# A change to a kernel

A Trainium2 kernel in raw Bass for eight cores. Each change is traced through the code before it is run; then its result is given, and at the end why.

## The inputs

From the reference program:

~~~python
kernel_name = 'mk_seq_preln_d1_jaxref_4096_3ba95e'
def setup_inputs(seed: int = 0):
    np.random.seed(seed)
    _w = jnp.asarray
    def _L0_attn_setup():
        import jax, jax.numpy as jnp
        import numpy as np
        B, S, H = (1, 2048, 4096)
        NH = 32
        Q_LORA, KV_LORA = (1536, 512)
        QK_NOPE, QK_ROPE = (128, 64)
        Q_HEAD = QK_NOPE + QK_ROPE
        V_HEAD = 128
        key = jax.random.key(seed)
        ks = jax.random.split(key, 12)
        def lin(k, out_d, in_d):
            s = 1.0 / np.sqrt(in_d)
            return jax.random.uniform(k, (out_d, in_d), jnp.float32, -s, s)
        return {'hidden_size': jax.random.normal(ks[0], (B, S, H), jnp.float32), 'Wq_c': lin(ks[1], Q_LORA, H), 'bq_c': jnp.zeros((Q_LORA,), jnp.float32), 'Wq_up': lin(ks[2], NH * Q_HEAD, Q_LORA), 'bq_up': jnp.zeros((NH * Q_HEAD,), jnp.float32), 'Wkv_c': lin(ks[3], KV_LORA + QK_ROPE, H), 'bkv_c': jnp.zeros((KV_LORA + QK_ROPE,), jnp.float32), 'Wkv_up': lin(ks[4], NH * (QK_NOPE + V_HEAD), KV_LORA), 'bkv_up': jnp.zeros((NH * (QK_NOPE + V_HEAD),), jnp.float32), 'Wo': lin(ks[5], H, V_HEAD), 'bo': jnp.zeros((H,), jnp.float32)}
    _L0_attn_in = _L0_attn_setup()
    def _L0_ffn_setup():
        import jax, jax.numpy as jnp
        import numpy as np
        B_, S, D_IN, D_OUT = (4, 2048, 4096, 4096)
        N, RANK, ALPHA = (8, 16, 32)
        SCALE = ALPHA / RANK
        key = jax.random.key(seed)
        kx, ka, kb, kw, kbias = jax.random.split(key, 5)
        x = jax.random.normal(kx, (B_, S, D_IN), dtype=jnp.float32)
        lora_A = jax.random.normal(ka, (N, RANK, D_IN), dtype=jnp.float32) * (1.0 / np.sqrt(D_IN))
        lora_B = jax.random.normal(kb, (N, D_OUT, RANK), dtype=jnp.float32) * (1.0 / np.sqrt(RANK))
        W = jax.random.normal(kw, (D_OUT, D_IN), dtype=jnp.float32) * (1.0 / np.sqrt(D_IN))
        bias = jax.random.normal(kbias, (D_OUT,), dtype=jnp.float32) * 0.01
        lora_weights = jnp.full((N,), 1.0 / N, dtype=jnp.float32)
        return {'x': x, 'lora_A': lora_A, 'lora_B': lora_B, 'W': W, 'bias': bias, 'lora_weights': lora_weights}
    _L0_ffn_in = _L0_ffn_setup()
    _d = {
        "L0_attn_hidden_size": _L0_attn_in["hidden_size"],
        "L0_attn_Wq_c": _L0_attn_in["Wq_c"],
        "L0_attn_bq_c": _L0_attn_in["bq_c"],
        "L0_attn_Wq_up": _L0_attn_in["Wq_up"],
        "L0_attn_bq_up": _L0_attn_in["bq_up"],
        "L0_attn_Wkv_c": _L0_attn_in["Wkv_c"],
        "L0_attn_bkv_c": _L0_attn_in["bkv_c"],
        "L0_attn_Wkv_up": _L0_attn_in["Wkv_up"],
        "L0_attn_bkv_up": _L0_attn_in["bkv_up"],
        "L0_attn_Wo": _L0_attn_in["Wo"],
        "L0_attn_bo": _L0_attn_in["bo"],
        "L0_ffn_lora_A": _L0_ffn_in["lora_A"],
        "L0_ffn_lora_B": _L0_ffn_in["lora_B"],
        "L0_ffn_W": _L0_ffn_in["W"],
        "L0_ffn_bias": _L0_ffn_in["bias"],
        "L0_ffn_lora_weights": _L0_ffn_in["lora_weights"],
    }
    _x0 = _d["L0_attn_hidden_size"]
    _d["L0_attn_hidden_size"] = jax.random.normal(jax.random.fold_in(jax.random.key(seed), 1), (1, 8192, 4096), dtype=_x0.dtype)
    del _x0
    return _d
~~~

## The kernel

This version passes the check below. Parts that the changes do not touch are left out, as marked.

~~~python
import math
import numpy as np
import concourse.bass as bass
import concourse.mybir as mybir
from concourse.bass_utils import run_bass_kernel_spmd
from contextlib import ExitStack
F32 = mybir.dt.float32
BF16 = mybir.dt.bfloat16
AF = mybir.ActivationFunctionType
ALU = mybir.AluOpType
AX = mybir.AxisListType
NCORE = 8
S = 8192
D = 4096
TOK = 1024
NPAIR = 16
NH = 32
NST = 32
QL = 1536
QH = 192
NOPE = 128
VH = 128
ISQ = 1.0 / math.sqrt(QH)
EPS = 1e-5
NTB = 16
FORDER = (4, 0, 1, 2, 3)
ST_SUM1 = 2
ST_SUM0 = 18
ST_NEGC = 24
ST_Q = (3, 5, 7, 11, 13, 15)
def build_nc():
    nc = bass.Bass("TRN2", target_bir_lowering=False)
    d_xT = nc.dram_tensor("xT_til", [NTB, 128, 32 * 512], F32, kind="ExternalInput")
    d_wqc = nc.dram_tensor("wqc_til", [4, 128, 32 * 384], F32, kind="ExternalInput")
    d_bqc = nc.dram_tensor("bqc_t", [128, 12], F32, kind="ExternalInput")
    d_wqup = nc.dram_tensor("wqup_til", [128, NPAIR, 12 * 384], F32, kind="ExternalInput")
    d_bqup = nc.dram_tensor("bqup_t", [128, 48], F32, kind="ExternalInput")
    d_wkvc = nc.dram_tensor("wkvc_til", [128, 32 * 576], F32, kind="ExternalInput")
    d_bkvc = nc.dram_tensor("bkvc_t", [128, 5], F32, kind="ExternalInput")
    d_wkK = nc.dram_tensor("wkK_til", [128, NH, 4 * 128], F32, kind="ExternalInput")
    d_bkK = nc.dram_tensor("bkupK_t", [128, 32], F32, kind="ExternalInput")
    d_wkV = nc.dram_tensor("wkV_til", [128, NH, 4 * 128], F32, kind="ExternalInput")
    d_bkV = nc.dram_tensor("bkvV_cols", [128, 32], F32, kind="ExternalInput")
    d_woT = nc.dram_tensor("woT", [VH, D], F32, kind="ExternalInput")
    d_bo = nc.dram_tensor("bo_t", [128, 32], F32, kind="ExternalInput")
    d_wfT = nc.dram_tensor("wffn_til", [32, 128, 32 * 128], F32, kind="ExternalInput")
    d_fb = nc.dram_tensor("ffnb_t", [128, 32], F32, kind="ExternalInput")
    d_laT = nc.dram_tensor("loraA_til", [128, 32 * 128], F32, kind="ExternalInput")
    d_lbT = nc.dram_tensor("loraBT", [128, D], F32, kind="ExternalInput")
    d_lw = nc.dram_tensor("lwrep", [128, 1], F32, kind="ExternalInput")
    d_ones = nc.dram_tensor("ones_row", [1, 128], F32, kind="ExternalInput")
    d_qcF = nc.dram_tensor("qcF_dram", [2, 128, 12 * 512], BF16)
    d_out = nc.dram_tensor("outT_c", [D, TOK], F32, kind="ExternalOutput")
    with ExitStack() as ctx:
        E = ctx.enter_context
        def sb(name, shape, dt=F32):
            return E(nc.sbuf_tensor(name, shape, dt))
        def sem(name):
            return E(nc.semaphore(name))
        sb_ones = sb("sb_ones", [1, 128])
        sb_bqc = sb("sb_bqc", [128, 12])
        sb_bqup = sb("sb_bqup", [128, 48])
        sb_bkvc = sb("sb_bkvc", [128, 5])
        sb_bkK = sb("sb_bkK", [128, 32])
        sb_bkV = sb("sb_bkV", [128, 32])
        sb_lw = sb("sb_lw", [128, 1])
        sb_coef = sb("sb_coef", [128, 1])
        sb_bvsum = sb("sb_bvsum", [128, 1])
        sb_invd = sb("sb_invd", [128, 128])
        sb_neg1 = sb("sb_neg1", [128, 1], BF16)
        sb_esq = sb("sb_esq", [128, 512])
        sb_nws = sb("sb_nws", [128, 5])
        sb_nwq = sb("sb_nwq", [128, 12])
        sb_invd_bf = sb("sb_invd_bf", [128, 128], BF16)
        sb_bo = sb("sb_bo", [128, 32])
# ... lines 76 to 87 left out
        AR_N = 51456
        OS_BASE = AR_N - 1536
        arena = sb("arena", [128, AR_N])
        class Carver:
            def __init__(self, base=0, limit=AR_N):
                self.off = base
                self.limit = limit
            def take(self, nfree, dtype):
                ef32 = nfree if dtype == F32 else (nfree + 1) // 2
                ef32 = (ef32 + 15) & ~15
                assert self.off + ef32 <= self.limit
                ap = arena[:, self.off:self.off + ef32]
                self.off += ef32
                if dtype == BF16:
                    ap = ap.bitcast(BF16)[:, 0:nfree]
                return ap
        ps = E(nc.psum_tensor("ps", [128, 4096], F32))
        def bank(b):
            return ps[:, b * 512:(b + 1) * 512]
        B = Carver()
        b_kvn = [B.take(S, BF16) for _ in range(4)]
        b_rope = B.take(S // 2, BF16)
        AB = B.off
        A = Carver(AB)
# ... lines 112 to 121 left out
        def a_wq(buf, dc):
            o = 2048 + 3072 * buf + (dc % 8) * 384
            return b_kvn[dc // 8][:, o:o + 384]
        B = Carver(a_x0, a_x0 + 4 * 2048)
        b_qch = B.take(12 * 512, BF16).rearrange("p (c f) -> p c f", c=12)
        b_wqup = B.take(12 * 384, BF16).rearrange("p (c f) -> p c f", c=12)
        b_Qn = [B.take(TOK, BF16) for _ in range(2)]
        b_Qr = [B.take(TOK, BF16) for _ in range(2)]
        b_wkK = [B.take(4 * 128, BF16).rearrange("p (c f) -> p c f", c=4)]
        b_wkV = [B.take(4 * 128, BF16).rearrange("p (c f) -> p c f", c=4)]
        B = Carver(AB, a_x0)
        b_K = [B.take(S, BF16) for _ in range(2)]
        b_Qn.append(B.take(TOK, BF16))
        b_Qr.append(B.take(TOK, BF16))
        B = Carver(a_x0 + 4 * 2048, OS_BASE)
        b_V = [B.take(S, BF16) for _ in range(2)]
# ... lines 138 to 145 left out
        C = Carver(0, 16384)
# ... lines 147 to 149 left out
        C = Carver(AB, AB + 4096)
        c_wf = [C.take(32 * 128, BF16).rearrange("p (c f) -> p c f", c=32) for _ in range(2)]
        C = Carver(a_x0, a_x0 + 3072 + 2304)
        c_xE = [C.take(TOK, F32) for _ in range(3)]
        c_woT = C.take(D, BF16)
        C = Carver(a_x0 + 8192, a_x0 + 8192 + 4096)
        c_xV = [C.take(TOK, F32) for _ in range(4)]
        C = Carver(a_x0 + 8192, a_x0 + 8192 + 4096)
        c_wf += [C.take(32 * 128, BF16).rearrange("p (c f) -> p c f", c=32) for _ in range(2)]
        C = Carver(16384, AB)
        c_lb = C.take(D, BF16)
        C = Carver(AB + 4096, a_x0)
        c_x2b = [C.take(TOK, BF16) for _ in range(8)]
        C = Carver(a_x0 + 3072 + 2304, a_x0 + 8192)
        c_m = C.take(TOK, F32)
        c_rs = C.take(TOK, F32)
        C = Carver(a_x0 + 8192 + 4096, OS_BASE)
# ... lines 167 to 174 left out
        def c_xT(i):
            return c_xV[i] if i < 4 else c_xE[i - 4] if i < 7 else c_ring[(i - 7) % 6]
        s_const = sem("s_const")
        s_xc = [sem(f"s_xc{i}") for i in range(8)]
# ... lines 179 to 182 left out
        s_qch = [sem("s_qch0"), sem("s_qch1")]
        s_qdup = sem("s_qdup")
        s_wkK = [sem("s_wkK0"), sem("s_wkK1")]
        s_wkV = [sem("s_wkV0"), sem("s_wkV1")]
# ... lines 187 to 216 left out
        nc_mm = sem("nc_mm")
        sc_mm = sem("sc_mm")
        pv_mm = sem("pv_mm")
        sum_mm = sem("sum_mm")
# ... lines 221 to 228 left out
        v_bvsum = sem("v_bvsum")
        q_ev = sem("q_ev")
        up_ev = sem("up_ev")
        os_zero = sem("os_zero")
        rope_mx = sem("rope_mx")
# ... lines 234 to 242 left out
        p_exp = sem("p_exp")
# ... lines 244 to 267 left out
        def kv_bank(tb, k):
            f = FORDER[k]
            return bank(f if f < 4 else 4 + 3 * (tb % 2))
        def ev_kv(tb, k):
            return (tb * 5 if tb < 2 else 24 + tb * 5) + k + 1
        def ev_q(j):
            return 10 + j + 1
        def xc(tb, c):
            n = tb * 4 + c
            return n % 8, 16 * (n // 8 + 1)
        def wait_phase_a(e):
            e.wait_ge(ev_fin, ev_kv(NTB - 1, 4))
            e.wait_ge(kv_mm, 5 * NTB)
            e.wait_ge(rope_lo, NTB)
            for i in range(2):
                e.wait_ge(s_rdup[i], 16 * NTB // 2)
            for i in range(2):
                e.wait_ge(s_qcst[i], 16 * 12)
        def wait_phase_b(e):
            e.wait_ge(os_bf, 1)
            e.wait_ge(pv_mm, NH * NST)
            e.wait_ge(p_exp, NH * NST * 2)
            e.wait_ge(up_ev, NH * 32)
        def wait_block_14(e):
            e.wait_ge(kv_mm, 5 * 15)
            e.wait_ge(sq_add, 16 * 15)
        def qev(p, g):
            return 8 * p + 4 * (g // 3) + (1, 2, 4)[g % 3]
        def up_bank(u):
            return bank(u % 4) if u < 32 else bank(6)
# ... lines 298 to 307 left out
        def wait_bank8(e, use):
            i = order8.index(use)
            if i == 0:
                return
            last = order8[i - 1]
            if last[0] == "q":
                e.wait_ge(q_ev, qev(last[1], last[2]))
            elif last[0] == "negc":
                e.wait_ge(negc, last[1] + 1)
            else:
                e.wait_ge(rcp, last[1] + 1)
        def sync_prog(y):
            for dst, src in [(sb_bo, d_bo), (sb_fb, d_fb), (sb_ones, d_ones), (sb_bqc, d_bqc),
# ... lines 321 to 323 left out
            def dup_rope(tb):
                y.wait_ge(ev_fin, ev_kv(tb, 0))
                y.dma_start(out=b_rope[64:128, tb * 256:tb * 256 + 256], in_=a_rst[tb % 2][0:64, :]).then_inc(s_rdup[tb % 2], 16)
            dup_rope(0)
            dup_rope(1)
# ... lines 329 to 333 left out
            for tb in range(2, NTB - 1):
                dup_rope(tb)
            def load_qch(p, half):
                y.dma_start(out=b_qch, in_=bass.AP(d_qcF, half * (128 * 12 * 512),
                                                   [[12 * 512, 128], [512, 12], [1, 512]])).then_inc(s_qch[half], 16)
            def dup_q_rope(p, half):
                y.wait_ge(q_ev, qev(p, 3 * half + 2))
                cols = slice(half * 512, half * 512 + 512)
                q0, q1 = b_Qr[2 * p % 3], b_Qr[(2 * p + 1) % 3]
                y.dma_start(out=q0[64:128, cols], in_=q0[0:64, cols]).then_inc(s_qdup, 16)
                y.dma_start(out=q1[0:64, cols], in_=q1[64:128, cols]).then_inc(s_qdup, 16)
            wait_block_14(y)
            for i in range(2):
# ... lines 347 to 357 left out
            def load_xT(i):
                slot = i if i < 7 else 7 + (i - 7) % 6
                y.dma_start(out=c_xT(i).rearrange("p (a b) -> p a b", a=2),
                            in_=bass.AP(d_xT, (i % 32) * 512, [[32 * 512, 128], [128 * 32 * 512, 2], [1, 512]])
                            ).then_inc(s_xT[slot], 16)
            y.wait_ge(pv_mm, NST * (NH - 1))
            y.wait_ge(q_mm, 6 * NPAIR)
            y.wait_ge(up_mm, 32 * NH)
            for i in range(13):
                load_xT(i)
            for i in range(13, 64):
                if i - 6 < 32:
                    y.wait_ge(x2_ev, i - 6 + 1)
                else:
                    y.wait_ge(fr_ev, 2 * (i - 6 - 32 + 1))
                load_xT(i)
            for i in range(4):
                y.wait_ge(s_out[i], 16 * 16)
        def gpsimd_prog(g):
            g.memset(a_w[:, :, 576:577], 1.0).then_inc(w1_set, 1)
            def load_x(n):
                g.dma_start(out=a_x[n % 8].rearrange("p c f -> p (c f)"),
                            in_=bass.AP(d_xT, (n // 4) * (128 * 32 * 512) + (n % 4) * 4096, [[32 * 512, 128], [1, 4096]])
                            ).then_inc(s_xc[n % 8], 16)
            def load_wq(pas):
                for l in range(4):
                    o = 2048 + 3072 * (pas % 2)
                    g.dma_start(out=b_kvn[l][:, o:o + 3072],
                                in_=bass.AP(d_wqc, pas * (128 * 32 * 384) + l * 3072, [[32 * 384, 128], [1, 3072]])
                                ).then_inc(s_wqc[pas % 2], 16)
# ... lines 388 to 398 left out
            for n in range(8, 4 * NTB):
# ... lines 400 to 402 left out
                elif m // 4 < 2:
                    g.wait_ge(qc_mm, 21 + 3 * (m // 4))
                else:
                    g.wait_ge(kv_mm, (m // 4 + 1) * 5)
                load_x(n)
            def load_wk(h):
                g.dma_start(out=b_wkK[h % 2], in_=bass.AP(d_wkK, h * 512, [[NH * 512, 128], [128, 4], [1, 128]])).then_inc(s_wkK[h % 2], 16)
                g.dma_start(out=b_wkV[h % 2], in_=bass.AP(d_wkV, h * 512, [[NH * 512, 128], [128, 4], [1, 128]])).then_inc(s_wkV[h % 2], 16)
            def load_wqup(p):
                g.dma_start(out=b_wqup, in_=bass.AP(d_wqup, p * (12 * 384), [[NPAIR * 12 * 384, 128], [384, 12], [1, 384]])).then_inc(s_wqup, 16)
# ... lines 413 to 416 left out
            for h in range(NH):
# ... lines 418 to 427 left out
                g.tensor_reduce(sb_km[:, :], sb_kmax[:, :], AX.C, ALU.max).then_inc(g_k, 1)
                if h % 2 == 0 and h // 2 + 1 < NPAIR:
                    g.wait_ge(q_mm, 6 * (h // 2 + 1))
                    load_wqup(h // 2 + 1)
            def load_wf(o):
                g.dma_start(out=c_wf[o % 4].rearrange("p c f -> p (c f)"),
                            in_=bass.AP(d_wfT, o * (128 * 32 * 128), [[32 * 128, 128], [1, 32 * 128]])).then_inc(s_wf[o % 4], 16)
            g.wait_ge(q_mm, 6 * NPAIR)
            g.wait_ge(up_mm, 32 * NH)
            g.wait_ge(sc_mm, 2 * NST * (NH - 1))
            g.dma_start(out=c_woT, in_=d_woT.ap()).then_inc(s_wo, 16)
            g.dma_start(out=c_la.rearrange("p c f -> p (c f)"), in_=d_laT.ap()).then_inc(s_la, 16)
            load_wf(0)
            load_wf(1)
            g.wait_ge(sc_mm, 2 * NST * NH)
            g.dma_start(out=c_lb, in_=d_lbT.ap()).then_inc(s_lb, 16)
            g.wait_ge(x2_ev, 4)
# ... lines 445 to 449 left out
        def scalar_prog(s):
            def squares(tb, i0, i1):
                for i in range(i0, i1):
                    slot, val = xc(tb, i // 4)
                    if i % 4 == 0:
                        s.wait_ge(s_xc[slot], val)
                    if i >= 2:
                        s.wait_ge(sq_add, tb * 16 + max(i - 2, 1))
                    elif tb > 0:
                        s.wait_ge(sq_add, (tb - 1) * 16 + 14 + i)
                    d = i % 4
                    s.activation(a_sq[i % 2], a_x[slot][:, 2 * d:2 * d + 2, :].rearrange("p c f -> p (c f)"),
                                 AF.Square).then_inc(sq_rdy, 1)
            def copy_row(tb):
                s.wait_ge(kv_mm, tb * 5 + 1)
                if tb >= 2:
                    s.wait_ge(ev1, ev_kv(tb - 2, 4) if tb >= 4 else ev_q(23))
                s.copy(a_m[tb % 2][64:65, :], kv_bank(tb, 0)[64:65, :]).then_inc(row_cp, 1)
            def copy_mean(tb):
                s.wait_ge(sb_mm, tb + 1)
                if tb >= 2:
                    s.wait_ge(ev2, ev_kv(tb - 2, 4) if tb >= 4 else ev_q(23))
                s.activation(a_rs[tb % 2], bank(5), AF.Square).then_inc(m2_cp1, 1)
                s.copy(a_m[tb % 2], bank(5)).then_inc(m_cp, 1)
            def root_rs(tb):
                s.wait_ge(var_r, tb + 1)
                s.activation(a_rs[tb % 2], a_rs[tb % 2], AF.Sqrt).then_inc(std_r, 1)
            def finish_kv(tb, k):
                f = FORDER[k]
                n = ev_kv(tb, k)
                s.wait_ge(ev2, n)
                cols = slice(tb * 512, tb * 512 + 512)
                if f == 4:
                    t = a_t[(n - 1) % 2][0:64, :].rearrange("p (j e k) -> p j e k", e=2, k=128)
                    s.activation(b_rope[0:64, tb * 256:tb * 256 + 256].rearrange("p (j k) -> p j k", k=128), t[:, :, 0, :],
                                 AF.Identity, bias=sb_bkvc[0:64, 4:5]).then_inc(rope_lo, 1)
                    if tb >= 2:
                        s.wait_ge(s_rdup[tb % 2], 16 * (tb // 2))
                    s.activation(a_rst[tb % 2][0:64, :].rearrange("p (j k) -> p j k", k=128), t[:, :, 1, :],
                                 AF.Identity, bias=sb_bkvc[0:64, 4:5]).then_inc(ev_fin, 1)
                else:
                    s.activation(b_kvn[f][:, cols], a_t[(n - 1) % 2], AF.Identity,
                                 bias=sb_bkvc[:, f:f + 1]).then_inc(ev_fin, 1)
            def finish_q(j):
                n = ev_q(j)
                fg = (j // 6) * 3 + j % 3
                s.wait_ge(ev2, n)
                if j >= 2:
                    s.wait_ge(s_qcst[j % 2], 16 * (j // 2))
                s.activation(a_qcst[j % 2], a_t[(n - 1) % 2], AF.Identity, bias=sb_bqc[:, fg:fg + 1]).then_inc(ev_fin, 1)
# ... lines 500 to 502 left out
            for tb in range(NTB):
                ahead = tb != 1 and tb < NTB - 1
                if ahead:
                    squares(tb + 1, 0, 4)
                copy_mean(tb)
                root_rs(tb)
                if ahead:
                    squares(tb + 1, 4, 6)
                finish_kv(tb, 0)
                finish_kv(tb, 1)
                if ahead:
                    squares(tb + 1, 6, 10)
                finish_kv(tb, 2)
                if ahead:
                    squares(tb + 1, 10, 14)
                finish_kv(tb, 3)
                if ahead:
                    squares(tb + 1, 14, 16)
                    copy_row(tb + 1)
                finish_kv(tb, 4)
                if tb == 1:
                    for j in range(24):
                        finish_q(j)
                    squares(2, 0, 16)
                    copy_row(2)
            wait_phase_a(s)
            def evict_up(u):
                h, i = u // 32, u % 32
                s.wait_ge(up_mm, u + 1)
                if i < 16:
                    if i == 0 and h >= 2:
                        s.wait_ge(sc_mm, 2 * NST * (h - 1))
                    s.activation(b_K[h % 2][:, i * 512:i * 512 + 512], up_bank(u), AF.Identity,
                                 bias=sb_bkK[:, h:h + 1]).then_inc(up_ev, 1)
                else:
                    if i == 16 and h >= 2:
                        s.wait_ge(pv_mm, NST * (h - 1))
                    s.copy(b_V[h % 2][:, (i - 16) * 512:(i - 16) * 512 + 512], up_bank(u)).then_inc(up_ev, 1)
            for u in range(32):
                evict_up(u)
            for h in range(NH):
                s.wait_ge(negc, h + 1)
                for st in range(NST):
                    n = h * NST + st
                    if n >= 3:
                        s.wait_ge(pv_mm, n - 2)
                        s.wait_ge(p_add, n - 2)
                    for half in range(2):
                        s.wait_ge(sc_mm, 2 * n + half + 1)
                        s.activation(b_P[n % 3][:, half * 1024:half * 1024 + 1024], ps[:, half * 1024:half * 1024 + 1024],
                                     AF.Exp, bias=sb_negc_col[:, h % 2:h % 2 + 1]).then_inc(p_exp, 1)
                    if h + 1 < NH:
                        evict_up((h + 1) * 32 + st)
            wait_phase_b(s)
            for dc in range(32):
                s.wait_ge(x2_ev, dc + 1)
                if dc >= 2:
                    s.wait_ge(sq2_add, max(dc - 2, 1))
                s.activation(c_sq[dc % 2], c_x2b[dc], AF.Square).then_inc(sq2_rdy, 1)
            s.wait_ge(mean_mm, 1)
            s.copy(c_m, ps[:, 0:1024]).then_inc(m2_cp, 1)
            s.wait_ge(var2, 1)
            s.activation(c_rs, c_rs, AF.Sqrt).then_inc(std2, 1)
            for i in range(64):
                s.wait_ge(fo, i + 1)
                s.dma_start(out=d_out[(i // 2) * 128:(i // 2) * 128 + 128, (i % 2) * 512:(i % 2) * 512 + 512],
                            in_=c_outs[i % 4]).then_inc(s_out[i % 4], 16)
        def vector_prog(v):
            v.wait_ge(s_const, 16 * 9)
            v.tensor_scalar(sb_coef[:, :], sb_lw[:, :], scalar1=2.0, scalar2=None, op0=ALU.mult).then_inc(v_coef, 1)
            v.reduce_sum(sb_bvsum[:, :], sb_bkV[:, :], AX.X).then_inc(v_bvsum, 1)
            v.memset(sb_invd[:, :], 1.0 / D).then_inc(a_set, 1)
            v.memset(sb_neg1[:, :], -1.0).then_inc(a_set, 1)
            v.memset(sb_onef[:, :], 1.0).then_inc(a_set, 1)
            v.memset(sb_invd_bf[:, :], 1.0 / D).then_inc(a_set, 1)
            v.tensor_tensor(sb_bres[:, :], sb_bo[:, :], sb_fb[:, :], ALU.add).then_inc(bres, 1)
            def add_squares(tb, i0, i1):
                for i in range(max(i0, 1), i1):
                    v.wait_ge(sq_rdy, tb * 16 + i + 1)
                    if i == 1:
                        if tb > 0:
                            v.wait_ge(sq_add, tb * 16)
                        v.tensor_tensor(a_acc, a_sq[0], a_sq[1], ALU.add).then_inc(sq_add, 1)
                    else:
                        v.wait_ge(sq_add, tb * 16 + i - 1)
                        v.tensor_tensor(a_acc, a_acc, a_sq[i % 2], ALU.add).then_inc(sq_add, 1)
                if i1 == 16:
                    v.wait_ge(sq_add, tb * 16 + 15)
                    if tb > 0:
                        v.wait_ge(eq_mm, tb)
                    v.tensor_tensor(sb_esq[:, :], a_acc[:, 0:512], a_acc[:, 512:1024], ALU.add).then_inc(sq_add, 1)
            def scales(tb):
                rs = a_rs[tb % 2]
                v.wait_ge(m2_cp1, tb + 1)
                v.wait_ge(eq_mm, tb + 1)
                v.scalar_tensor_tensor(rs, bank(6), EPS, rs, op0=ALU.add, op1=ALU.subtract).then_inc(var_r, 1)
                v.wait_ge(std_r, tb + 1)
                v.reciprocal(rs, rs).then_inc(rs_r, 1)
            def evict(n, rows, bk, nws, tb):
                t = a_t[(n - 1) % 2][0:rows, :]
                if n > 2:
                    v.wait_ge(ev_fin, n - 2)
                v.wait_ge(rs_r, tb + 1)
                v.wait_ge(m_cp, tb + 1)
                v.scalar_tensor_tensor(t, a_m[tb % 2][0:rows, :], nws, bk, op0=ALU.mult, op1=ALU.add).then_inc(ev1, 1)
                v.wait_ge(ev1, n)
                v.tensor_tensor(t, t, a_rs[tb % 2][0:rows, :], ALU.mult).then_inc(ev2, 1)
            def evict_kv(tb, k):
                f = FORDER[k]
                rows = 128 if f < 4 else 64
                v.wait_ge(kv_mm, tb * 5 + k + 1)
                v.wait_ge(nws_ev, 2)
                evict(ev_kv(tb, k), rows, kv_bank(tb, k)[0:rows, :], sb_nws[0:rows, f:f + 1], tb)
# ... lines 616 to 619 left out
            for tb in range(NTB):
                ahead = tb != 1 and tb < NTB - 1
                if ahead:
                    add_squares(tb + 1, 0, 4)
# ... lines 624 to 647 left out
            def evict_q(p, g):
                half, qch = g // 3, g % 3
                cols = slice(half * 512, half * 512 + 512)
                v.wait_ge(q_mm, 6 * p + g + 1)
                if p > 0:
                    v.wait_ge(q_max, p)
                if qch < 2:
                    h = 2 * p + qch
                    if h >= 3:
                        v.wait_ge(sc_mm, 2 * NST * (h - 2))
                    parts = [(b_Qn[h % 3], slice(0, 128))]
                else:
                    parts = [(b_Qr[2 * p % 3], slice(0, 64)), (b_Qr[(2 * p + 1) % 3], slice(64, 128))]
                    if p > 0:
                        v.wait_ge(sc_mm, 2 * NST * (2 * p - 1))
                n = qev(p, g) - len(parts)
                for i, (q, r) in enumerate(parts):
                    v.tensor_scalar(q[r, cols], bank(7)[r, :], scalar1=sb_bqup[r, 3 * p + qch:3 * p + qch + 1], scalar2=ISQ,
                                    op0=ALU.add, op1=ALU.mult).then_inc(q_ev, 1)
                for i, (q, r) in enumerate(parts):
                    v.wait_ge(q_ev, n + i + 1)
                    v.tensor_reduce(sb_qmx[r, g:g + 1], q[r, cols], AX.X, ALU.max, apply_absolute_value=True).then_inc(q_gmax, 1)
            def pair_max(p):
                v.wait_ge(q_gmax, 8 * p + 8)
                if p > 0:
                    v.wait_ge(g_q, p)
                v.tensor_reduce(sb_qmax[:, :], sb_qmx[:, :], AX.X, ALU.max).then_inc(q_max, 1)
            def k_tile_max(h, i):
                v.wait_ge(up_ev, 32 * h + i + 1)
                if h > 0:
                    v.wait_ge(k_max, h)
                v.tensor_reduce(sb_kmx[:, i:i + 1], b_K[h % 2][:, i * 512:i * 512 + 512], AX.X, ALU.max,
                                apply_absolute_value=True).then_inc(k_tmax, 1)
            def head_max(h):
                v.wait_ge(k_tmax, 16 * h + 16)
                v.wait_ge(rope_mx, 1)
                if h > 0:
                    v.wait_ge(g_k, h)
                v.tensor_reduce(sb_kmax[:, :], sb_kmx[:, :], AX.X, ALU.max).then_inc(k_max, 1)
            def bound(h):
                v.wait_ge(g_q, h // 2 + 1)
                v.wait_ge(g_k, h + 1)
                if h > 0:
                    v.wait_ge(nc_mm, h)
                v.tensor_tensor(sb_cqk[:, :], sb_qm[:, :], sb_km[:, :], ALU.mult).then_inc(cqk1, 1)
                v.wait_ge(cqk1, h + 1)
                v.tensor_scalar(sb_cqk[:, :], sb_cqk[:, :], scalar1=-float(QH), scalar2=-45.0,
                                op0=ALU.mult, op1=ALU.max).then_inc(cqk2, 1)
            def shift(h):
                v.wait_ge(nc_mm, h + 1)
                if h >= 2:
                    v.wait_ge(p_exp, 2 * NST * (h - 1))
                v.tensor_copy(sb_negc_col[:, h % 2:h % 2 + 1], bank(7)[:, 0:1]).then_inc(negc, 1)
            def epilogue(e):
                v.wait_ge(sum_mm, e + 1)
                v.reciprocal(b_fold, bank(7)).then_inc(rcp, 1)
                v.wait_ge(rcp, e + 1)
                v.wait_ge(pv_mm, 16 * (e + 1))
                v.tensor_tensor(b_fold, bank(4 + e % 2), b_fold, ALU.mult).then_inc(o_mul, 1)
                v.wait_ge(o_mul, e + 1)
                v.wait_ge(os_zero, 1)
                o = b_osum[:, (e % 2) * 512:(e % 2) * 512 + 512]
                if e > 1:
                    v.wait_ge(o_add, e - 1)
                v.tensor_tensor(o, o, b_fold, ALU.add).then_inc(o_add, 1)
            def row_sums(n):
                e, i = n // 16, n % 16
                pa, pb = b_P[n % 3][:, 0:1024], b_P[n % 3][:, 1024:2048]
                v.wait_ge(p_exp, 2 * n + 2)
                if i == 0:
                    if e > 0:
                        v.wait_ge(fold, e)
                    v.tensor_tensor(b_acc, pa, pb, ALU.add).then_inc(p_add, 1)
                else:
                    if i > 1:
                        v.wait_ge(acc_add, 15 * e + i - 1)
# ... lines 724 to 731 left out
            for g in range(3):
                evict_q(0, g)
            v.tensor_reduce(sb_kmx[:, 16:17], b_rope, AX.X, ALU.max, apply_absolute_value=True).then_inc(rope_mx, 1)
            for i in range(16):
                k_tile_max(0, i)
# ... lines 737 to 742 left out
            for h in range(NH):
                for st in range(NST):
                    row_sums(h * NST + st)
                    if h + 1 < NH and 1 <= st <= 16:
                        k_tile_max(h + 1, st - 1)
                    if st == ST_SUM1 and h > 0:
                        epilogue(2 * h - 1)
                    if st in ST_Q and h % 2 == 1 and h + 1 < NH:
                        evict_q((h + 1) // 2, ST_Q.index(st))
                    if st == ST_SUM0:
                        epilogue(2 * h)
                    if h + 1 < NH:
                        if st == 17:
                            head_max(h + 1)
                            if h % 2 == 1:
                                pair_max((h + 1) // 2)
                        if st == 20:
                            bound(h + 1)
                        if st == ST_NEGC:
                            shift(h + 1)
            epilogue(2 * NH - 1)
# ... lines 764 to 769 left out
            def add_squares2(dc):
                v.wait_ge(sq2_rdy, dc + 1)
                if dc == 1:
                    v.tensor_tensor(c_acc, c_sq[0], c_sq[1], ALU.add).then_inc(sq2_add, 1)
                else:
                    v.wait_ge(sq2_add, dc - 1)
                    v.tensor_tensor(c_acc, c_acc, c_sq[dc % 2], ALU.add).then_inc(sq2_add, 1)
            for dc in range(32):
                v.wait_ge(op_mm, dc + 1)
                v.wait_ge(s_xT[dc if dc < 7 else 7 + (dc - 7) % 6], 16 if dc < 7 else 16 * ((dc - 7) // 6 + 1))
                v.scalar_tensor_tensor(c_x2b[dc], ps[:, 3072:4096], sb_bo[:, dc:dc + 1], c_xT(dc),
                                       op0=ALU.add, op1=ALU.add).then_inc(x2_ev, 1)
# ... lines 782 to 789 left out
            def copy_sums(n):
                v.wait_ge(nw_mm, n + 1)
                v.tensor_copy(sb_nwf[:, n:n + 1], bank(7)[:, n:n + 1]).then_inc(nw_ev, 1)
# ... lines 793 to 801 left out
            for o in range(32):
                copy_sums(o + 1)
                for j in range(2):
                    n = 2 * o + j
                    half = slice(j * 512, j * 512 + 512)
                    if n >= 2:
                        v.wait_ge(fo, n - 1)
                    v.wait_ge(fr_mm, n + 1)
                    v.wait_ge(bres, 1)
                    v.wait_ge(s_xT[7 + (25 + o) % 6], 16 * ((25 + o) // 6 + 1))
                    v.scalar_tensor_tensor(c_t2[j], bank(6), sb_bres[:, o:o + 1], c_xT(32 + o)[:, half],
                                           op0=ALU.add, op1=ALU.add).then_inc(fr_ev, 1)
                    v.wait_ge(ff_mm, n + 1)
                    v.wait_ge(nw_ev, o + 2)
                    v.scalar_tensor_tensor(c_t1[j], c_m[:, half], sb_nwf[:, o + 1:o + 2], bank((2 * o + 4) % 6 + j),
                                           op0=ALU.mult, op1=ALU.add).then_inc(ff_a, 1)
                    v.wait_ge(ff_a, n + 1)
                    v.wait_ge(rs2, 1)
                    v.tensor_tensor(c_t1[j], c_t1[j], c_rs[:, half], ALU.mult).then_inc(ff_b, 1)
                    v.wait_ge(ff_b, n + 1)
                    v.wait_ge(fr_ev, n + 1)
# ... lines 823 to 825 left out
        def tensor_prog(t):
            def kv_chunk(tb, k, c):
                f = FORDER[k]
                rows = 128 if f < 4 else 65
                slot, val = xc(tb, c)
                if c == 0 and f == 4:
                    if tb == 1:
                        t.wait_ge(nws_ev, 2)
                    elif tb == 2:
                        t.wait_ge(nws_ev, 14)
                    elif tb > 2:
                        t.wait_ge(ev1, ev_kv(tb - 2, 0))
                elif c == 0 and tb > 0:
                    t.wait_ge(ev1, ev_q(20 + f) if tb == 2 else ev_kv(tb - 1, k))
                if k == 0:
                    t.wait_ge(s_xc[slot], val)
                    if tb == 0:
                        t.wait_ge(s_wkvc[c], 16)
                for d in range(8):
                    dc = c * 8 + d
                    mm = t.matmul(kv_bank(tb, k)[0:rows, :], a_w[:, dc, f * 128:f * 128 + rows], a_x[slot][:, d, :],
                                  start=(dc == 0), stop=(dc == 31))
                if c == 3:
                    mm.then_inc(kv_mm, 1)
                elif k == 4 and tb >= 2:
                    mm.then_inc(x_rd, 1)
            def kv_block(tb, k):
                for c in range(4):
                    kv_chunk(tb, k, c)
            def statistics(tb):
                t.wait_ge(row_cp, tb + 1)
                if tb > 0:
                    t.wait_ge(m_cp, tb)
                    t.wait_ge(m2_cp1, tb)
                t.matmul(bank(5), sb_invd[64:65, :], a_m[tb % 2][64:65, :], start=True, stop=True).then_inc(sb_mm, 1)
                t.wait_ge(sq_add, (tb + 1) * 16)
                if tb > 0:
                    t.wait_ge(var_r, tb)
                t.matmul(bank(6), sb_invd[:, :], sb_esq[:, :], start=True, stop=True).then_inc(eq_mm, 1)
            def weight_sums(bk, col, rows, chunks):
                for dc in range(32):
                    mm = t.matmul(bk[0:rows, col:col + 1], chunks(dc), sb_neg1[:, :], start=(dc == 0), stop=(dc == 31))
                return mm
            t.wait_ge(s_const, 16 * 9)
            t.wait_ge(a_set, 4)
# ... lines 871 to 874 left out
            for f in range(5):
                rows = 128 if f < 4 else 64
                mm = weight_sums(bank(7), f, rows, lambda dc: a_w[:, dc, f * 128:f * 128 + rows])
            mm.then_inc(nws_mm, 1)
            statistics(0)
            for tb in range(1, NTB):
# ... lines 881 to 885 left out
                if tb == 1:
                    for j in range(24):
# ... lines 888 to 891 left out
                        if qtb == 0:
                            t.wait_ge(nws_ev, 2 + fg)
                            weight_sums(bank(4), 8 + fg, 128, lambda dc: a_wq(pas % 2, dc)[:, fi * 128:fi * 128 + 128]).then_inc(nws_mm, 1)
                        t.wait_ge(ev1, ev_kv(1, j + 1) if j < 4 else ev_q(j - 4))
                        for dc in range(32):
                            mm = t.matmul(bank(j % 4), a_wq(pas % 2, dc)[:, fi * 128:fi * 128 + 128],
                                          a_x[qtb * 4 + dc // 8][:, dc % 8, :], start=(dc == 0), stop=(dc == 31))
                            if pas == 3 and fi == 2 and dc in (7, 15, 23):
                                mm.then_inc(x_rd, 1)
                        mm.then_inc(qc_mm, 1)
            def q_group(p, g):
                half, qch = g // 3, g % 3
                if qch == 0:
                    t.wait_ge(s_qch[half], 16 * (p + 1))
                t.wait_ge(s_wqup, 16 * (p + 1))
                wait_bank8(t, ("q", p, g))
                for ql in range(12):
                    mm = t.matmul(bank(7), b_wqup[:, ql, qch * 128:qch * 128 + 128], b_qch[:, ql, :],
                                  start=(ql == 0), stop=(ql == 11))
                mm.then_inc(q_mm, 1)
            def up_tile(u):
                h, i = u // 32, u % 32
                if i == 0:
                    t.wait_ge(s_wkK[h % 2], 16 * (h // 2 + 1))
                if i == 16:
                    t.wait_ge(s_wkV[h % 2], 16 * (h // 2 + 1))
                if u >= 32:
                    t.wait_ge(up_ev, u)
                elif u >= 4:
                    t.wait_ge(up_ev, u - 3)
                bk = up_bank(u)
                if i < 16:
                    for lat in range(4):
                        mm = t.matmul(bk, b_wkK[h % 2][:, lat, :], b_kvn[lat][:, i * 512:i * 512 + 512],
                                      start=(lat == 0), stop=(lat == 3))
                else:
                    for c in range(4):
                        k = (i - 16) * 512 + c * 128
                        for lat in range(4):
                            mm = t.matmul(bk[:, c * 128:c * 128 + 128], b_kvn[lat][:, k:k + 128], b_wkV[h % 2][:, lat, :],
                                          start=(lat == 0), stop=(lat == 3))
                mm.then_inc(up_mm, 1)
            def shift_mm(h):
                t.wait_ge(cqk2, h + 1)
                wait_bank8(t, ("negc", h))
                t.matmul(bank(7)[:, 0:1], sb_ones[:, :], sb_cqk[:, :], start=True, stop=True).then_inc(nc_mm, 1)
            def sums_mm(e):
                t.wait_ge(fold, e + 1)
                wait_bank8(t, ("sum", e))
                t.matmul(bank(7), sb_onef[:, :], b_fold, start=True, stop=True).then_inc(sum_mm, 1)
            def scores(n):
                h, st = n // NST, n % NST
                qb, i = st // 16, st % 16
                if st == 0:
                    t.wait_ge(up_ev, 32 * (h + 1))
                    t.wait_ge(q_ev, 8 * (h // 2 + 1))
                    t.wait_ge(s_qdup, 64 * (h // 2 + 1))
                q = slice(qb * 512, qb * 512 + 512)
                qn, qr, kk = b_Qn[h % 3][:, q], b_Qr[h % 3], b_K[h % 2]
                for j in range(4):
                    if n > 0 and j % 2 == 0:
                        t.wait_ge(p_exp, 2 * n - 1 + j // 2)
                    t.matmul(bank(j), kk[:, (4 * i + j) * 128:(4 * i + j) * 128 + 128], qn, start=True, stop=False)
                for j in range(2):
                    kp = slice((2 * i + j) * 128, (2 * i + j) * 128 + 128)
                    t.matmul(bank(2 * j), b_rope[0:64, kp], qr[0:64, q], start=False, stop=True, tile_position=(0, 0))
                    t.matmul(bank(2 * j + 1), b_rope[64:128, kp], qr[64:128, q], start=False, stop=True,
                             tile_position=(64, 0)).then_inc(sc_mm, 1)
            def values(n):
                h, st = n // NST, n % NST
                e, i = n // 16, st % 16
                if i == 0 and e >= 2:
                    t.wait_ge(o_mul, e - 1)
                t.wait_ge(p_exp, 2 * n + 2)
                for j in range(4):
                    mm = t.matmul(bank(4 + e % 2), b_V[h % 2][:, (4 * i + j) * 128:(4 * i + j) * 128 + 128],
                                  b_P[n % 3][:, j * 512:j * 512 + 512], start=(i == 0 and j == 0), stop=(i == 15 and j == 3))
                mm.then_inc(pv_mm, 1)
            t.wait_ge(ev1, ev_kv(NTB - 1, 0))
            for g in range(3):
                q_group(0, g)
            wait_phase_a(t)
            for u in range(16):
                up_tile(u)
            for g in range(3, 6):
                q_group(0, g)
            for u in range(16, 32):
                up_tile(u)
            shift_mm(0)
            for h in range(NH):
                for st in range(NST):
                    n = h * NST + st
                    scores(n)
                    if n > 0:
                        values(n - 1)
                    if h + 1 < NH:
                        up_tile((h + 1) * 32 + st)
                    if st == ST_SUM1 and h > 0:
                        sums_mm(2 * h - 1)
                    if st in ST_Q and h % 2 == 1 and h + 1 < NH:
                        q_group((h + 1) // 2, ST_Q.index(st))
                    if st == ST_SUM0:
                        sums_mm(2 * h)
                    if st == ST_NEGC and h + 1 < NH:
                        shift_mm(h + 1)
            values(NH * NST - 1)
            sums_mm(2 * NH - 1)
            wait_phase_b(t)
            def attention_out(dc):
                if dc > 0:
                    t.wait_ge(x2_ev, dc)
                for j in range(2):
                    mm = t.matmul(bank(6 + j), c_woT[:, dc * 128:dc * 128 + 128], b_osbf[:, j * 512:j * 512 + 512],
                                  start=True, stop=True)
                mm.then_inc(op_mm, 1)
            def use_x2(dc):
                t.wait_ge(x2_ev, dc + 1)
                for b, w, done in ((0, sb_invd_bf[:, :], mean_mm), (2, c_la[:, dc, :], la_mm), (4, c_wf[0][:, dc, :], None)):
                    for j in range(2):
                        mm = t.matmul(bank(b + j), w, c_x2b[dc][:, j * 512:j * 512 + 512], start=(dc == 0),
                                      stop=(dc == 31 and b < 4))
                    if dc == 31 and b < 4:
                        mm.then_inc(done, 1)
            t.wait_ge(s_wo, 16)
            attention_out(0)
            t.wait_ge(s_la, 16)
            t.wait_ge(s_wf[0], 16)
            for dc in range(1, 32):
                attention_out(dc)
                use_x2(dc - 1)
            use_x2(31)
            t.wait_ge(sq2_add, 31)
            for j in range(2):
                mm = t.matmul(bank(6 + j), sb_invd[:, :], c_acc[:, j * 512:j * 512 + 512], start=True, stop=True)
            mm.then_inc(eq2_mm, 1)
            def row_sums(n):
                if n == 0:
                    t.wait_ge(var2, 1)
                else:
                    t.wait_ge(nw_ev, n)
                for dc in range(32):
                    w = c_la[:, dc, :] if n == 0 else c_wf[(n - 1) % 4][:, dc, :]
                    mm = t.matmul(bank(7)[:, n:n + 1], w, sb_neg1[:, :], start=(dc == 0), stop=(dc == 31))
                mm.then_inc(nw_mm, 1)
            def residual(o, j):
                n = 2 * o + j
                if n > 0:
                    t.wait_ge(fr_ev, n)
                else:
                    t.wait_ge(var2, 1)
                t.matmul(bank(6), c_woT[:, o * 128:o * 128 + 128], b_osbf[:, j * 512:j * 512 + 512],
                         start=True, stop=True).then_inc(fr_mm, 1)
            def ffn(o):
                b = (2 * o + 4) % 6
# ... lines 1046 to 1050 left out
                for j in range(2):
                    if o >= 3:
                        t.wait_ge(ff_a, 2 * (o - 3) + j + 1)
                    for dc in range(32):
                        mm = t.matmul(bank(b + j), c_wf[o % 4][:, dc, :], c_x2b[dc][:, j * 512:j * 512 + 512],
                                      start=(dc == 0), stop=False)
                    if j == 0 and o > 1:
                        residual(o - 2, 1)
                    if j == 0 and o == 1:
                        row_sums(1)
                row_sums(o + 1)
            def lora(o):
                b = (2 * o + 4) % 6
                for j in range(2):
                    t.matmul(bank(b + j), c_lb[:, o * 128:o * 128 + 128], c_hT[:, j * 512:j * 512 + 512],
                             start=False, stop=True).then_inc(ff_mm, 1)
            row_sums(0)
            ffn(1)
# ... lines 1069 to 1072 left out
            for o in range(32):
                residual(o, 0)
                if o + 2 < 32:
                    ffn(o + 2)
                    lora(o + 2)
                else:
                    residual(o, 1)
        with nc.Block() as block:
# ... lines 1081 to 1086 left out
def _stage(inputs):
    g = lambda k: np.asarray(inputs[k], np.float32)
    X = g("L0_attn_hidden_size").reshape(S, D)
# ... lines 1090 to 1104 left out
    C = np.ascontiguousarray
    PERM, KPERM, VPERM = [], [], []
# ... lines 1107 to 1143 left out
    XT = X.reshape(NTB, 512, 32, 128).transpose(0, 3, 2, 1).reshape(NTB, 128, 32 * 512)
# ... lines 1145 to 1150 left out
def kernel(**inputs):
    in_maps = _stage(inputs)
    nc = build_nc()
    res = run_bass_kernel_spmd(nc, in_maps, core_ids=list(range(NCORE)))
    out = np.concatenate([np.asarray(res.results[c]["outT_c"]).T for c in range(NCORE)], axis=0)
    return out.reshape(1, S, D).astype(np.float32)
~~~

## The check

Each version is built for the chip and then run in the instruction-level simulator with its race detector on. The run must end, and the outputs must be finite and agree with the reference within bounds. A version can fail by a data race, a semaphore race, a deadlock, NaN or inf, wrong values, a read of memory that it has not written, or a refusal by the build. The simulator fills memory that was never written with NaN and refuses most reads of bytes that still belong to an earlier tile.

## Change 1, to the kernel above

~~~diff
--- before.py
+++ after.py
@@ -27,7 +27,7 @@
 ST_SUM1 = 2
 ST_SUM0 = 18
 ST_NEGC = 24
-ST_Q = (3, 5, 7, 11, 13, 15)
+ST_Q = (5, 7, 9, 11, 13, 15)
 def build_nc():
     nc = bass.Bass("TRN2", target_bir_lowering=False)
     d_xT = nc.dram_tensor("xT_til", [NTB, 128, 32 * 512], F32, kind="ExternalInput")
@@ -551,8 +551,8 @@
                         s.wait_ge(sc_mm, 2 * n + half + 1)
                         s.activation(b_P[n % 3][:, half * 1024:half * 1024 + 1024], ps[:, half * 1024:half * 1024 + 1024],
                                      AF.Exp, bias=sb_negc_col[:, h % 2:h % 2 + 1]).then_inc(p_exp, 1)
-                    if h + 1 < NH:
-                        evict_up((h + 1) * 32 + st)
+                        if half == 0 and 0 < n <= 32 * (NH - 1):
+                            evict_up(31 + n)
             wait_phase_b(s)
             for dc in range(32):
                 s.wait_ge(x2_ev, dc + 1)
@@ -939,27 +939,40 @@
                 t.wait_ge(fold, e + 1)
                 wait_bank8(t, ("sum", e))
                 t.matmul(bank(7), sb_onef[:, :], b_fold, start=True, stop=True).then_inc(sum_mm, 1)
-            def scores(n):
+            def rope_half(n, half):
                 h, st = n // NST, n % NST
                 qb, i = st // 16, st % 16
-                if st == 0:
-                    t.wait_ge(up_ev, 32 * (h + 1))
-                    t.wait_ge(q_ev, 8 * (h // 2 + 1))
-                    t.wait_ge(s_qdup, 64 * (h // 2 + 1))
-                q = slice(qb * 512, qb * 512 + 512)
-                qn, qr, kk = b_Qn[h % 3][:, q], b_Qr[h % 3], b_K[h % 2]
-                for j in range(4):
-                    if n > 0 and j % 2 == 0:
-                        t.wait_ge(p_exp, 2 * n - 1 + j // 2)
-                    t.matmul(bank(j), kk[:, (4 * i + j) * 128:(4 * i + j) * 128 + 128], qn, start=True, stop=False)
-                for j in range(2):
-                    kp = slice((2 * i + j) * 128, (2 * i + j) * 128 + 128)
-                    t.matmul(bank(2 * j), b_rope[0:64, kp], qr[0:64, q], start=False, stop=True, tile_position=(0, 0))
-                    t.matmul(bank(2 * j + 1), b_rope[64:128, kp], qr[64:128, q], start=False, stop=True,
-                             tile_position=(64, 0)).then_inc(sc_mm, 1)
+                if half == 0:
+                    if st == 0:
+                        t.wait_ge(up_ev, 32 * h + 16)
+                        t.wait_ge(q_ev, 8 * (h // 2 + 1))
+                        t.wait_ge(s_qdup, 64 * (h // 2 + 1))
+                    if n > 0:
+                        t.wait_ge(p_exp, 2 * n - 1)
+                qr, q = b_Qr[h % 3], slice(qb * 512, qb * 512 + 512)
+                kp = slice((2 * i + half) * 128, (2 * i + half) * 128 + 128)
+                t.matmul(bank(2 * half), b_rope[0:64, kp], qr[0:64, q], start=(half == 0), stop=(half == 1),
+                         tile_position=(0, 0))
+                mm = t.matmul(bank(2 * half + 1), b_rope[64:128, kp], qr[64:128, q], start=(half == 0), stop=(half == 1),
+                              tile_position=(64, 0))
+                if half == 1:
+                    mm.then_inc(sc_mm, 1)
+            def nope_half(n, half):
+                h, st = n // NST, n % NST
+                qb, i = st // 16, st % 16
+                if half == 1 and n > 0:
+                    t.wait_ge(p_exp, 2 * n)
+                qn, kk = b_Qn[h % 3][:, qb * 512:qb * 512 + 512], b_K[h % 2]
+                for j in (2 * half, 2 * half + 1):
+                    mm = t.matmul(bank(j), kk[:, (4 * i + j) * 128:(4 * i + j) * 128 + 128], qn,
+                                  start=(half == 1), stop=(half == 0))
+                if half == 0:
+                    mm.then_inc(sc_mm, 1)
             def values(n):
                 h, st = n // NST, n % NST
                 e, i = n // 16, st % 16
+                if st == 0:
+                    t.wait_ge(up_ev, 32 * (h + 1))
                 if i == 0 and e >= 2:
                     t.wait_ge(o_mul, e - 1)
                 t.wait_ge(p_exp, 2 * n + 2)
@@ -978,14 +991,20 @@
             for u in range(16, 32):
                 up_tile(u)
             shift_mm(0)
+            last = NH * NST - 1
+            rope_half(0, 0)
+            nope_half(0, 0)
+            nope_half(0, 1)
             for h in range(NH):
                 for st in range(NST):
                     n = h * NST + st
-                    scores(n)
-                    if n > 0:
-                        values(n - 1)
+                    rope_half(n, 1)
+                    if n < last:
+                        rope_half(n + 1, 0)
+                        nope_half(n + 1, 0)
                     if h + 1 < NH:
                         up_tile((h + 1) * 32 + st)
+                    values(n)
                     if st == ST_SUM1 and h > 0:
                         sums_mm(2 * h - 1)
                     if st in ST_Q and h % 2 == 1 and h + 1 < NH:
@@ -994,7 +1013,8 @@
                         sums_mm(2 * h)
                     if st == ST_NEGC and h + 1 < NH:
                         shift_mm(h + 1)
-            values(NH * NST - 1)
+                    if n < last:
+                        nope_half(n + 1, 1)
             sums_mm(2 * NH - 1)
             wait_phase_b(t)
             def attention_out(dc):
~~~

### Trace

1. The diff, in order.
 - `ST_Q` becomes (5, 7, 9, 11, 13, 15): the steps at which `q_group` and `evict_q` use bank 7.
 - Scalar: `evict_up(31 + n)` moves between the two Exp halves; it reads bank 6, writes `b_K`/`b_V` and increments `up_ev`.
 - Tensor: `scores` is split into `rope_half` and `nope_half`. Banks 0-1 take rope first, banks 2-3 take nope first. The head-start wait on `up_ev` falls from `32 * (h + 1)` to `32 * h + 16`.
 - `values` gains the wait `up_ev >= 32 * (h + 1)` at st 0.
 - The loop is rotated: a preamble of three calls, then rope(n,1), rope(n+1,0), nope(n+1,0), up_tile, values(n), bank-7 work, nope(n+1,1).

2. `ST_Q`. At odd h, tensor and vector both call group index 0..5 at steps 5..15. Sums at 2 come before and sums at 18 after, so the printed uses stay in one order on both engines. Most of the lines building `order8` are left out, so its contents cannot be checked. `pair_max` at st 17 still follows the last `evict_q` at 15.

3. Eviction count. The condition `0 < n <= 32 * (NH - 1)` gives n = 1..992, hence u = 32..1023. With 32 early ones that is 1024, which matches `up_ev >= NH * 32` in `wait_phase_b`. At n=1, `evict_up(32)` waits `up_mm >= 33`, and up_tile(32) is issued in tensor iteration 0. At n=992, u=1023 needs up_tile(1023), issued in iteration 991. No miss.

4. Can the new order deadlock? Tensor iteration n issues up_tile(n+32), which waits `up_ev >= n+32`, reached by `evict_up(31+n)`. That eviction follows Exp(n,0), which needs `sc_mm >= 2n+1` from nope(n,0). For n=1: nope(1,0) is issued in iteration 0, so sc_mm reaches 3, Exp(1,0) runs, evict_up(32) runs, and up_tile(33) passes at `up_ev >= 33`. `values(n)` waits `p_exp >= 2n+2`, which needs rope(n,1), issued at the top of the same iteration. At n=992, `values` needs up_ev 1024, met after Exp(992,0). `k_tile_max(h+1, st-1)` needs tile 31+n, evicted in scalar step n. No cycle is visible.

5. `sc_mm` numbering. nope(0,0) gives 1, rope(0,1) gives 2, nope(1,0) gives 3, rope(1,1) gives 4. In general nope(n,0) gives 2n+1 and rope(n,1) gives 2n+2, as the Exp waits expect. The last, rope(1023,1), gives 2048 = 2·32·32.

6. Accumulation flags. Banks 0-1: rope has `start=(half == 0)` True, then nope has `start=(half == 1)` False and stop True. Banks 2-3: nope has start True, then rope has start False and stop True. Each bank therefore has one opening matmul and one adding matmul. Does the second row tile share a bank with the first? Within a rope call the (0,0) tile goes to bank 2·half and the (64,0) tile to 2·half+1, so no. The Trainium skill's TensorE page says matmuls start and end in program order; its PSUM page warns about different row tiles in one bank, and these are in different banks.

7. Steady-state bank reuse. rope(n+1,0) overwrites banks 0-1 after `p_exp >= 2n+1`, which is Exp(n,0). nope(n+1,1) overwrites banks 2-3 after `p_exp >= 2n+2`, which is Exp(n,1). For n=500 these are 1001 and 1002. Closed for n > 0.

8. First trip, n = 0: who last used banks 0-3? `up_bank(u)` is `bank(u % 4) if u < 32`, so up tiles 28, 29, 30, 31 are written to banks 0, 1, 2, 3 and read out by scalar:
 `s.copy(b_V[h % 2][...], up_bank(u)).then_inc(up_ev, 1)`.
 The question is whether the preamble's writes wait for these copies. `rope_half(0, 0)` at st 0 waits `up_ev >= 32 * 0 + 16 = 16`, and `if n > 0` skips the p_exp wait. The old `scores(0)` waited `up_ev >= 32`, which covered all four copies.

9. Do earlier tensor waits cover it? `up_tile(u)` for 4 <= u < 32 waits `up_ev >= u - 3`; the last, u=31, waits 28. Count 28 means tiles 0..27 are evicted. Copy of tile 28 raises up_ev to 29, and no printed tensor wait asks for 29 or more before the preamble.

10. Could another chain imply it? Between up_tile(31) and the preamble stands `shift_mm(0)`, which waits `cqk2 >= 1`. That comes from `bound(0)`, through `g_q` and `g_k`. The printed source of `g_k` follows k-maximum work, and `k_tile_max(0, i)` waits at most `up_ev >= 16`. The `negc` bank-8 wait concerns bank 7 through `q_ev` or `rcp`/`negc`. `q_ev >= 8` and `s_qdup >= 64` follow the q groups, whose tensor work precedes tiles 16..31. Parts of the vector, gpsimd and sync programs are left out; no printed line in these chains carries up_ev 29..32. Scalar program order does not help, because tensor waits on no scalar increment after up_ev 28.

11. Result at the preamble. rope(0,0) writes bank 0 and bank 1 with scalar's copies of tiles 28 and 29 unordered. nope(0,1) likewise writes banks 2-3 with no p_exp wait, against tiles 30 and 31. Scalar lags by construction: tensor may finish tile 31 with only 28 evictions known. The new `values(0)` wait on 32 stands later in the tensor queue and protects `b_V` only. The PSUM page states that a TensorE write and a ScalarE read in one bank and quadrant at once is a collision; semaphores must order them.

12. Later heads. rope(32h,0) is in iteration 32h-1, after up_tile(32h+30) waited `up_ev >= 32h+30`, and K tiles 32h..32h+15 are covered. Tiles u >= 32 use bank 6, so the fault of step 8 does not recur.

13. K, V and Q reuse. `evict_up` at i=0 waits `sc_mm >= 64(h-1)`, the final rope of head h-2, after all its nope matmuls in tensor order. `evict_q` thresholds 64(h-2) and 64(2p-1) likewise mark finished heads. `b_P[n % 3]` still waits pv_mm and p_add n-2. These close.

14. Weighing. Flags, counts and progress hold. The lowered head-start wait leaves banks 0-3 unprotected at n=0: tensor overwrites them while the last four V evictions are only bounded by up_ev 28. The race detector is expected to report this tensor-write against scalar-read before any numerical comparison; lost V values would be a consequence. The forecast is a data race in PSUM.

Verdict before the run: it fails with a data race (chance of passing: 6 in 100).

### Result

The version failed with a data race.

~~~text
PsumBankConflict: PSUM bank conflict (core 0): PE WRITE(ps) and the earlier Activation READ(ps) both use PSUM bank 0, partitions 0-31, and nothing orders them: the earlier instruction is Activation instruction #469 and engine PE is only synchronized with Activation instructions through #468.
Prior Instruction I-48765 : ACT TensorCopy out=[dt.bfloat16@arena_set+77888:[[102912, 128], [1, 512]]] in=[dt.float32@ps_set:[[4096, 128], [1, 512]]]  update:S[up_ev]++1
Current Instruction I-4662 :  PE Matmult out=[dt.float32@ps_set:[[4096, 128], [1, 512]]] in=[dt.bfloat16@arena_set+68160:[[102912, 64], [1, 512]], dt.bfloat16@arena_set+32768:[[102912, 64], [1, 128]]] start_tensor_calc=True stop_tensor_calc=False tile_size=(64, 128) tile_position=(0, 0) 
~~~

## Trying a fix

Steps 8 to 11 found it: `Activation instruction #469` is the `up_ev` copy of tile 28 from bank 0, and PE's `#468` matches count 28. The preamble needs `up_ev >= 32` once, covering banks 0-3; later heads use bank 6 and keep their head start.

~~~diff
--- before.py
+++ after.py
@@ -993,4 +993,5 @@
             shift_mm(0)
             last = NH * NST - 1
+            t.wait_ge(up_ev, 32)
             rope_half(0, 0)
             nope_half(0, 0)
~~~

Count 32 places the copies of tiles 28 to 31 before every preamble matmul. Scalar reaches it without scores: its first 32 evictions precede the first `negc` wait, and all 32 tiles are issued already, so no cycle arises. The counts of `sc_mm`, `p_exp` and `up_ev` stay unchanged. The remaining risk is a fault hidden behind the first one, chiefly in the left-out construction of `order8` or the left-out load waits under the new order. Chance of passing: 87 in 100.

The patched version passed the check.

The run confirms that waiting for count 32 before the preamble orders the four V copies, and that the run ends with outputs in bounds; the patched version was not run on a chip. The patch cures the fault. It gives up only the overlap of the first head's opening matmuls with those copies; later heads keep their head start. The left-out building of `order8` and the load waits held in this run.

## Why change 1 failed

The Trainium skill's PSUM page gives the deciding rule: a TensorE write and a ScalarE read in one bank and quadrant at once collide, with error 1004 and mostly wrong data in the read. Before the change, the wait on `32 * (h + 1)` in `scores` protected banks 0 to 3. On hardware the same could happen if the accesses overlap in time (not run).

The trace in hindsight. The forecast was right. Steps 8 and 9 decided it: the lowered wait gives 16 at h = 0, and `up_tile(31)` waits only for 28. Steps 2 and 10 rested partly on left-out lines: `order8`, and the vector, gpsimd and sync parts. The result settles the doubt in step 10, since no hidden chain orders that copy. It also settles the bank-0 case in step 11; banks 1 to 3 were not reported separately, but the same wait on 32 covers them. The pass of the patched version supports the no-deadlock, flag and count findings of steps 3 to 7 in the simulator only.

To carry over. When a wait that was sized for one buffer is lowered during a reordering, check what else the old count protected at the first trip, here PSUM banks that prologue tiles share with the loop's first matmuls.
